# A change to a kernel

A Trainium2 kernel in Tile for eight cores. Each change is traced through the code before it is run; then its result is given, and at the end why.

## The inputs

From the reference program:

~~~python
kernel_name = 'mk_early_fusion_d1_tok_img768_r4_190a8d'
~~~

The reference program's inputs, by name, type and shape, before any split over the cores:

~~~text
x: bfloat16 [32, 3, 96, 96]
txt: bfloat16 [32, 128, 192]
L0_tok_W: bfloat16 [192, 768]
L0_tok_b: bfloat16 [192]
L0_tok_cls_tok: bfloat16 [1, 1, 192]
L0_tok_pos_emb: bfloat16 [1, 37, 192]
L0_attn_W_qkv: bfloat16 [192, 4608]
L0_attn_b_qkv: bfloat16 [4608]
L0_attn_W_proj: bfloat16 [1536, 192]
L0_attn_b_proj: bfloat16 [192]
L0_ffn_gate_w: bfloat16 [8, 192]
L0_ffn_w13: bfloat16 [8, 1024, 192]
L0_ffn_w2: bfloat16 [8, 192, 512]
L0_ffn_norm_w: bfloat16 [8, 192]
~~~

## The kernel

This version passes the check below. Parts that the changes do not touch are left out, as marked.

~~~python
import contextlib
import ml_dtypes
import numpy as np
import concourse.bass as bass
import concourse.tile as tile
from concourse import mybir
F32 = mybir.dt.float32
F16 = mybir.dt.float16
BF16 = mybir.dt.bfloat16
AF = mybir.ActivationFunctionType
ALU = mybir.AluOpType
AX = mybir.AxisListType
PSUM = bass.MemoryType.PSUM
DRAM = bass.MemoryType.DRAM
D = 192
T = 165
NI = 37
NX = 128
# ... lines 19 to 25 stand in the diff
        "x": (c8, None, None, None),
        "txt": (c8, None, None),
        "L0_ffn_w13": (c8, None, None),
        "L0_ffn_w2": (c8, None, None),
        "L0_ffn_norm_w": (c8, None),
    }
def kernel(tc, ins, outs):
    nc = tc.nc
    out = outs[0]
    groups = [list(range(8))]
    k = np.arange(128)[:, None]
    m = np.arange(128)[None, :]
    one = np.ones((128, 128))
    selm = np.zeros((128, 4 * NI))
    for c in range(4 * NI):
# ... lines 41 to 48 stand in the diff
    with contextlib.ExitStack() as st:
        sm = st.enter_context(tc.tile_pool(name="small", bufs=4))
        cp = st.enter_context(tc.tile_pool(name="const", bufs=1))
        dr = st.enter_context(tc.tile_pool(name="dram", bufs=1, space=DRAM))
        pbig = st.enter_context(tc.tile_pool(name="pbig", bufs=3, space=PSUM))
        pe_ = st.enter_context(tc.tile_pool(name="pe", bufs=2, space=PSUM))
        stw = st.enter_context(contextlib.ExitStack())
        w1 = stw.enter_context(tc.tile_pool(name="work1", bufs=1))
        wk = stw.enter_context(tc.tile_pool(name="work", bufs=2))
        stp = stw.enter_context(contextlib.ExitStack())
        pro = stp.enter_context(tc.tile_pool(name="pro", bufs=1, side="right"))
        def big():
            return pbig.tile([128, 1024], F32, name="big")
        warm = cp.tile([128, 512], BF16, name="warm")
        nc.vector.memset(warm[:], 0.0)
        idb = cp.tile([128, 128], BF16, name="idb")
# ... lines 65 to 69 left out
        txt = pro.tile([NX, 4, D], BF16, name="txt")
        nc.scalar.dma_start(out=txt[:], in_=ins["txt"].rearrange("b t d -> t b d"))
        W = ins["L0_attn_W_qkv"]
        bq = ins["L0_attn_b_qkv"][:].unsqueeze(0)
        wA = [w1.tile([128, 1536], BF16, name=f"wA{c}") for c in range(3)]
# ... lines 75 to 84 left out
        cst = cp.tile([128, NCST], F16, name="cst")
# ... lines 86 to 89 left out
        bproj = w1.tile([128, D], BF16, name="bproj")
        nc.sync.dma_start(out=bproj[:], in_=ins["L0_attn_b_proj"][:].unsqueeze(0).to_broadcast([128, D]))
# ... lines 92 to 94 left out
        nw = ins["L0_ffn_norm_w"][0].unsqueeze(1)
# ... lines 96 to 98 left out
        gate8 = pro.tile([8, D], BF16, name="gate8")
        nc.gpsimd.dma_start(out=gate8[:], in_=ins["L0_ffn_gate_w"][:, :])
        mhalf = cp.tile([128, 4], F32, name="mhalf")
        nc.vector.memset(mhalf[:], -0.5)
        ebase = cp.tile([128, 4], F32, name="ebase")
        nc.vector.memset(ebase[:], float(np.e))
        pT = w1.tile([96, 2368], BF16, name="pT")[0:48, :].rearrange("p (a b) -> p a b", a=16)
        nc.vector.memset(pT[:, :, 0:4 * NI:NI], 0.0)
        mv1 = cp.tile([128, 6, 2], F32, name="mv1")
        nc.vector.memset(mv1[:], 1.0)
        mv2 = cp.tile([128, 6, 2], F32, name="mv2")
        nc.vector.memset(mv2[:], 1.0)
        a16s = []
        for i in range(2):
# ... lines 113 to 127 stand in the diff
                nc.tensor.matmul(wps[:, 0:512], warm[:, 0:128], warm[:], start=True, stop=True)
        keep_warm(12)
        tr = pro.tile([96, 2, 16, 3, 16], BF16, name="ew1")
        wt = w1.tile([96, 16, D], BF16, name="wp")[0:48]
        xr = pro.tile([96, 4, 6, 48], BF16, name="ew0")
# ... lines 133 to 136 left out
        def xflip(b, eng):
            pp = pe_.tile([48, 6, 96], BF16, name="pE")
            for gx in range(6):
                nc.tensor.transpose(pp[:, gx, :], xr[:, b, gx, :], idb[0:96, 0:96])
            o0 = b * NI + 1
            eng(pT[:, :, o0:o0 + 36].rearrange("p py (gy gx) -> p py gy gx", gx=6),
# ... lines 143 to 149 stand in the diff
                for py in range(16):
                    nc.tensor.transpose(pp[:, py, 0:96], tr[:, i, py].rearrange("e c px -> e (c px)"), idb[0:96, 0:96])
                nc.vector.tensor_copy(wt[:, 0:8, i * 96:(i + 1) * 96], pp[:, 0:8, 0:96])
                nc.scalar.copy(wt[:, 8:16, i * 96:(i + 1) * 96], pp[:, 8:16, 0:96])
# ... lines 154 to 160 stand in the diff
            nc.tensor.matmul(po[0:nt, 0:D], selb[:, c0:c0 + nt], tab[:], start=False, stop=True)
            h_ = pro.tile([128, D], F32, name=f"himg{i}")
            nc.scalar.copy(h_[0:nt, :], po[0:nt, 0:D])
            hsrc[4 + i] = h_
        def stats(h, nt, mv):
            bs = sm.tile([128, 6], F32, name="bs")
            nc.vector.bn_stats(bs[0:nt, :], h[0:nt, :])
            nc.vector.bn_aggr(mv[0:nt, :], bs[0:nt, :])
        def rsq(dst, src, mu=None, nb=None):
            t_ = sm.tile([128, 4], F32, name="lnt")
            n_ = dst.shape[1]
            nc.gpsimd.tensor_scalar(t_[:, 0:n_], src, 1e-5, None, op0=ALU.add)
            nc.gpsimd.tensor_tensor(dst, t_[:, 0:n_], mhalf[:, 0:n_], op=ALU.pow)
            nc.vector.scalar_tensor_tensor(nb, mu, -1.0, dst, op0=ALU.mult, op1=ALU.mult)
# ... lines 175 to 177 left out
        def transp(hl, nt):
            pp = pbig.tile([128, 3, 128], F16, name="big")
            for c in range(3):
                nc.tensor.transpose(pp[:, c, 0:nt], hl[0:nt, c * 128:(c + 1) * 128], cm_(0, nt, nt))
            return pp
        hnT = [w1.tile([128, 3, T], F16, name=f"hnT{b}") for b in range(4)]
        hnI = w1.tile([128, 2, 4 * NI], F16, name="hnI")
        hres = [None] * 6
        hls = {}
        def ln1a(i):
            nt = ntok[i]
            h = hsrc[i]
            hn = wk.tile([128, D], F32, name="hn")
            hl = wk.tile([128, 384], F16, name="hl")
            nc.scalar.activation(hl[0:nt, 0:192], h[0:nt, :], AF.Identity, bias=nb1t[0:nt, i:i + 1], scale=rs1[i][0:nt, :])
            nc.vector.tensor_scalar(hn[0:nt, :], h[0:nt, :], mv1[0:nt, i, 0:1], rs1[i][0:nt, :], op0=ALU.subtract, op1=ALU.mult)
            hilo(hn, nt, hl)
            nc.vector.memset(hl[0:nt, 255:256], 1.0)
            hls[i] = hl
        def ln1b(i):
            nt = ntok[i]
            pp = transp(hls[i], nt)
# ... lines 200 to 208 stand in the diff
            hr = cp.tile([128, D], F32, name=f"hres{i}")
            nc.gpsimd.tensor_tensor(hr[0:nt, :], hsrc[i][0:nt, :], bproj[0:nt, :], op=ALU.add)
            hres[i] = hr
        rs1t = cp.tile([128, 6], F32, name="rs1t")
        nb1t = cp.tile([128, 6], F32, name="nb1t")
        rs1 = [rs1t[:, i:i + 1] for i in range(6)]
        def rsq1(i0, i1):
            rsq(rs1t[:, i0:i1], mv1[:, i0:i1, 1], mv1[:, i0:i1, 0], nb1t[:, i0:i1])
        wpair = [None] * 2
        def dup(c):
            nc.vector.tensor_copy(wB[c][64:127, :], wB[c][0:63, :])
            if c < 2:
                wpair[c] = []
                for i, w_ in enumerate((wA[c], wB[c])):
                    t_ = w1.tile([128, 4, 2, 64], BF16, name=f"wbp{c}{i}")
                    nc.vector.tensor_copy(t_[:].rearrange("p s g d -> p g s d"),
                                          w_[:].rearrange("p (g s d) -> p g s d", g=2, s=4)[:, :, :, 128:192])
                    wpair[c].append(t_)
        vd = [dr.tile([T, 1536], F16, name=f"vd{b}") for b in range(4)]
        vsbs = {}
        def vproj(i, hfs=(0, 1)):
            nt = ntok[i]
            if hfs[0] == 0:
                vsbs[i] = w1.tile([128, 1536], F16, name="vsb")
            vsb = vsbs[i]
            for hf in hfs:
# ... lines 235 to 241 stand in the diff
                eng(vsb[0:nt, hf * 768:(hf + 1) * 768].rearrange("p (a b) -> p a b", a=2),
                    pv[0:nt, :].rearrange("p (a b) -> p a b", a=2)[:, :, 0:384])
            if hfs[-1] == 0:
                return
            if i < 4:
# ... lines 247 to 253 stand in the diff
            v0 = wk.tile([83, 8, D], F16, name="v0")
            v1 = wk.tile([82, 8, D], F16, name="v1")
            nc.sync.dma_start(out=v0[:], in_=rows[0:83])
            nc.sync.dma_start(out=v1[:], in_=rows[83:165])
            vt[b] = (v0, v1)
# ... lines 259 to 261 left out
        def qkproj(b, res):
            rhs_h = [hnT[b][:, kt, :] for kt in range(3)]
            qa = [wk.tile([128, ROWS], F16, name=f"qa{i}") for i in range(2)]
            qb = wk.tile([128, ROWS], F16, name="qb")
            ka = [wk.tile([128, ROWS], F16, name=f"ka{i}") for i in range(2)]
            kb = wk.tile([128, ROWS], F16, name="kb")
            res.extend([(qa[0], ka[0]), (qa[0], ka[1]), (qa[1], ka[0]), (qb, kb)])
# ... lines 269 to 272 left out
            def lo_op(out_, pin, hi_):
                pend.append(lambda: nc.vector.tensor_sub(out_, pin, hi_))
            def chunk_a(which, g):
                dst = (qa, ka)[which]
                wk3 = (wA[which], wB[which], wA[which])
                ps = big()
                p4 = ps[:].rearrange("p (s t) -> p s t", s=4)
                for s4 in range(4):
                    c0 = (g * 4 + s4) * D
                    for kt in range(3):
                        nc.tensor.matmul(p4[:, s4, 0:T], wk3[kt][:, c0:c0 + 128], rhs_h[kt], start=(kt == 0), stop=(kt == 2))
                pin = p4[:, :, 0:T].rearrange("p s t -> p t s")
                nc.scalar.activation(v4(dst[0][:], g), pin, AF.Identity)
                flush()
                lo_op(v4(dst[1][:], g), pin, v4(dst[0][:], g))
            def chunk_b(which):
                ps = big()
                p4 = ps[:].rearrange("p (s t) -> p s t", s=4)
                for s4 in range(4):
                    for kt in range(3):
                        lw = wpair[which][kt % 2][:, s4].rearrange("p g d -> p (g d)")
                        nc.tensor.matmul(p4[:, s4, 0:T], lw, rhs_h[kt], start=(kt == 0), stop=(kt == 2))
                hi = (qb, kb)[which]
                flush()
                for g in range(2):
                    pin = p4[g * 64:(g + 1) * 64, :, 0:T].rearrange("p s t -> p t s")
                    (nc.vector.tensor_copy if which and g else nc.scalar.copy)(v4(hi[0:64, :], g), pin)
# ... lines 300 to 306 stand in the diff
            yield
            chunk_a(1, 1)
            yield
            chunk_b(0)
            yield
            chunk_a(0, 0)
            yield
            chunk_a(0, 1)
# ... lines 315 to 321 stand in the diff
                self.b, self.hp, self.pairs = b, hp, pairs
                self.a16 = a16s[hp % 2]
                self.nm = sm.tile([83, 4], F32, name="nm")
                self.ss = sm.tile([83, 4], F32, name="ss")
            def energy(self, ih):
                h = self.hp * 2 + ih
                nm, a16 = self.nm, self.a16
                pE = pe_.tile([83, 2, T], F32, name="pE")
                for j in range(2):
                    q0 = h * T + j * 82
                    for n_, (q_, k_) in enumerate(self.pairs):
                        nc.tensor.matmul(pE[:, j, :], q_[:, q0:q0 + 83], k_[:, h * T:(h + 1) * T], start=(n_ == 0), stop=(n_ == 3))
                nc.vector.tensor_reduce(nm[:, 2 * ih:2 * ih + 2], pE[:], axis=AX.X, op=ALU.max, negate=True)
# ... lines 335 to 345 stand in the diff
                    for u in range(4):
                        c0 = (u // 2) * T + (u % 2) * 82
                        nc.tensor.matmul(pA[:, kt, c0:c0 + 83], self.a16[:, u, kt * 83:kt * 83 + 83], self.dg[:, u, :], start=True, stop=True)
                self.at = wk.tile([83, 2, 2 * T], F16, name="at")
                nc.scalar.activation(self.at[:], pA[:, :, 0:2 * T], AF.Copy, scale=RSC)
            def av(self):
                b, hp = self.b, self.hp
                pO = big()[0:96, :].rearrange("p (k c) -> p k c", k=2)
                for dh in range(2):
                    for ih in range(2):
                        for kt in range(2):
                            kk = 83 - kt
# ... lines 358 to 366 stand in the diff
            n_ = 0
            for s in range(8):
# ... lines 369 to 378 stand in the diff
            stats(hres[i], nt, mv2[:, slot[i], :])
        ealls = [cp.tile([128, 8, n_], F16, name=f"eall{n}") for n, n_ in enumerate((1024, 1024, 768))]
        gT = cp.tile([128, 2, 8], BF16, name="gT")
        def experts():
            nwf = pro.tile([128, 2], F32, name="nwf")
            nc.vector.tensor_copy(nwf[:], nwa[:])
            ews = [pro.tile([128, n_], F16, name=f"ew{n}") for n, n_ in enumerate((1024, 1024, 768))]
            for a in range(2):
                ppa = pbig.tile([128, 4, 128], BF16, name="big")
                for c in range(4):
                    nc.tensor.transpose(ppa[:, c, :], w13s[:, a * 4 + c, 0:128], idb[:])
                nc.scalar.activation(ews[0][:, a * 512:(a + 1) * 512], ppa[:].rearrange("p a b -> p (a b)"), AF.Copy, scale=nwf[:, 0:1])
                yield
            pw2 = pbig.tile([128, 4, D], BF16, name="big")
# ... lines 393 to 396 left out
            yield
# ... lines 398 to 400 left out
            for a in range(2):
                ppb = pbig.tile([128, 4, 128], BF16, name="big")
                for c in range(4):
                    nc.tensor.transpose(ppb[:, c, :], w13d[:, a * 4 + c, :, :].rearrange("p a b -> p (a b)"), idb[:])
                nc.scalar.activation(ews[1][:, a * 512:(a + 1) * 512], ppb[:].rearrange("p a b -> p (a b)"), AF.Copy, scale=nwf[:, 1:2])
                yield
            yield
            for n in (0, 2, 1):
                with tc.collective(replica_groups=groups, shared_outs=[ealls[n][:]], sems=1) as cc:
                    (rs_,) = cc.sems
                    cc.remote_dma_broadcast_einops(ealls[n][:], ews[n][:], remote_sem=rs_, repeat="R p f -> S p R f")
                    cc.wait_inc(rs_, 16, acquire=[ealls[n][:]])
# ... lines 413 to 416 left out
            pg = pbig.tile([128, 2, 8], BF16, name="big")
            for a in range(2):
                nc.tensor.transpose(pg[:, a, :], g8[:, a, :], idb[0:8, 0:8])
            nc.vector.tensor_copy(gT[:], pg[:])
        lsc = cp.tile([128, 6], F32, name="lsc")
# ... lines 422 to 428 stand in the diff
            s0 = slot[tl[0]]
            sl = slice(s0, s0 + n_)
            var = mv2[:, sl, 1]
            rstd = sm.tile([128, 4], F32, name="rstd2")[:, 0:n_]
            nb = sm.tile([128, 4], F32, name="nb2")
            q = sm.tile([128, 4, 4], F32, name="q4")
            q0, q1, q2, q3 = (q[:, c, 0:n_] for c in range(4))
            G = nc.gpsimd
            G.tensor_scalar(q3, var, 1e-5, None, op0=ALU.add)
            G.tensor_tensor(rstd, q3, mhalf[:, 0:n_], op=ALU.pow)
            G.tensor_tensor(q0, rstd, rstd, op=ALU.mult)
            G.tensor_tensor(q0, q0, var, op=ALU.mult)
            G.tensor_scalar(q1, q0, 4.0, 1e-6, op0=ALU.mult, op1=ALU.add)
            G.tensor_tensor(q2, q1, mhalf[:, 0:n_], op=ALU.pow)
            yield
            yield
            yield
            zsc = sm.tile([128, 4], F32, name="zsc")
# ... lines 447 to 455 stand in the diff
                    zhl[i] = cp.tile([128, 384], F16, name=f"zhl{i}")
                    nc.scalar.activation(zhl[i][0:nt, 0:192], hres[i][0:nt, :], AF.Identity, bias=nb[0:nt, a:a + 1], scale=zsc[0:nt, a:a + 1])
                    nc.vector.tensor_scalar(z[0:nt, :], hres[i][0:nt, :], mv2[0:nt, s0 + a, 0:1], zsc[0:nt, a:a + 1], op0=ALU.subtract, op1=ALU.mult)
                    zz.append((z, nt, zhl[i]))
                for a_ in zz:
                    hilo(*a_)
                yield
            yield
            if g == 1:
                yield
            for a in range(n_):
                i = tl[a]
                nt = ntok[i]
                pp = transp(zhl[i], nt)
                nc.scalar.copy(zT[g][:, :, a * 128:a * 128 + nt], pp[:, :, 0:nt])
                if a % 2:
                    yield
            if g == 1:
                yield
            pl = big()
            for a in range(n_):
                for kt in range(3):
                    nc.tensor.matmul(pl[:, a * 8:a * 8 + 8], zT[g][:, kt, a * 128:(a + 1) * 128], gT[:, kt % 2, :], start=(kt == 0), stop=(kt == 2))
            yield
            def bc(ap):
                return ap.to_broadcast([128, n_, 8])
            lg = sm.tile([128, 4, 8], F32, name="lg")[:, 0:n_, :]
            nc.vector.tensor_tensor(lg, pl[:, 0:8 * n_].rearrange("p (a e) -> p a e", e=8), bc(lsc[:, sl].unsqueeze(2)), op=ALU.mult)
            m8 = sm.tile([128, 4, 8], F32, name="m8")
            for a in range(n_):
                nc.vector.max(m8[:, a, :], lg[:, a, :])
            nc.vector.tensor_tensor(sel[:, sl, :], lg, bc(m8[:, 0:n_, 1:2]), op=ALU.is_ge)
            dd = sm.tile([128, 4], F32, name="dd")[:, 0:n_]
            nc.vector.tensor_tensor(dd, m8[:, 0:n_, 1], m8[:, 0:n_, 0], op=ALU.subtract)
# ... lines 490 to 496 stand in the diff
            if g == 1:
                yield
                counts()
                yield
                positions()
                yield
            is1 = sm.tile([128, 4, 8], F32, name="is1")[:, 0:n_, :]
            nc.vector.tensor_tensor(is1, lg, bc(m8[:, 0:n_, 0:1]), op=ALU.is_ge)
            w1_ = sm.tile([128, 4], F32, name="w1")[:, 0:n_]
            w2_ = sm.tile([128, 4], F32, name="w2")[:, 0:n_]
            nc.vector.tensor_scalar(w1_, ex, 1.0, None, op0=ALU.add)
            nc.vector.reciprocal(w1_, w1_)
            nc.vector.tensor_tensor(w2_, w1_, ex, op=ALU.mult)
            nc.vector.tensor_tensor(w1_, w1_, w2_, op=ALU.subtract)
            nc.vector.tensor_tensor(is1, is1, bc(w1_.unsqueeze(2)), op=ALU.mult)
            wg = wgt[:, sl, :]
# ... lines 513 to 519 stand in the diff
        msk = cp.tile([128, 8], F32, name="msk")
        cw = cp.tile([128, 6, 8], F32, name="cw")
        pid = nc.vector.partition_id()
        nc.vector.tensor_copy(msk[:], cst[:, bass.ds(NCST - 8 - pid, 8)])
        def counts():
            pc = big()
            for n_, i in enumerate(order):
                nc.tensor.matmul(pc[:, 0:8], cm_(2, ntok[i], 128), sel[0:ntok[i], slot[i], :], start=(n_ == 0), stop=(n_ == 5))
            nc.vector.tensor_copy(cnt[:], pc[:, 0:8])
            with tc.collective(replica_groups=groups, shared_outs=[call[:]], sems=1) as cc:
                (rs_,) = cc.sems
                cc.remote_dma_broadcast_einops(call[:], cnt[:], remote_sem=rs_, repeat="R p f -> S p R f")
                cc.wait_inc(rs_, 16, acquire=[call[:]])
# ... lines 533 to 546 stand in the diff
                    nc.tensor.matmul(pl_[:, sl:sl + 8], cm_(ci, kk, 128), sel[0:kk, slot[src], :], start=(n_ == 0), stop=(n_ == len(terms) - 1))
            nc.vector.tensor_copy(posl[:], pl_[:, 0:48].rearrange("p (a e) -> p a e", e=8))
        def combine_weights():
            cmk = cp.tile([128, 8, 8], F32, name="cmk")
            nc.vector.tensor_mul(cmk[:], call[:], msk[:].unsqueeze(2).to_broadcast([128, 8, 8]))
            off = cp.tile([128, 8], F32, name="off")
            nc.vector.tensor_reduce(off[:], cmk[:].rearrange("p r e -> p e r"), axis=AX.X, op=ALU.add)
            nc.vector.tensor_tensor(posl[:], posl[:], off[:].unsqueeze(1).to_broadcast([128, 6, 8]), op=ALU.add)
            nc.vector.scalar_tensor_tensor(cw[:], posl[:], CAP, wgt[:], op0=ALU.is_lt, op1=ALU.mult)
            sx = cp.tile([128, 6], F32, name="sx")
            nc.vector.tensor_reduce(sx[:], cw[:], axis=AX.X, op=ALU.add)
            nc.vector.tensor_tensor(sx[:], sx[:], lsc[:], op=ALU.mult)
            for i in order:
                nt = ntok[i]
                nc.vector.scalar_tensor_tensor(hres[i][0:nt, :], zhl[i][0:nt, 0:192], sx[0:nt, slot[i]:slot[i] + 1], hres[i][0:nt, :], op0=ALU.mult, op1=ALU.add)
# ... lines 562 to 571 stand in the diff
        wp = w1.tile([96, 16, D], BF16, name="wp")
        nc.sync.dma_start(out=wp[:], in_=ins["L0_attn_W_proj"].rearrange("(a p) d -> p a d", p=96))
        w13s = pro.tile([128, 8, D], BF16, name="w13s")
        nc.sync.dma_start(out=w13s[:], in_=ins["L0_ffn_w13"][0].rearrange("(a p) d -> p a d", p=128))
        dup(2)
        for i in range(1, 4):
            stats(hsrc[i], 128, mv1[:, i, :])
        vproj(0, (0,))
        stats(hsrc[4], ntok[4], mv1[:, 4, :])
        rsq1(4, 5)
        ln1a(4)
        vproj(0, (1,))
        keep_warm(4)
        dup(1)
# ... lines 586 to 604 stand in the diff
                un = Unit(b, hp, allpairs[b])
                un.energy(0)
                if b < 3:
                    if hp == 0:
# ... lines 609 to 785 stand in the diff
~~~

## The check

Each version is built for the chip and then run in the instruction-level simulator with its race detector on. The run must end, and the outputs must be finite and agree with the reference within bounds. A version can fail by a data race, a semaphore race, a deadlock, NaN or inf, wrong values, a read of memory that it has not written, or a refusal by the build. The simulator fills memory that was never written with NaN and refuses most reads of bytes that still belong to an earlier tile. Tile gives a tile its slot at its first write; tiles of one tag take their slots in the order in which the code first writes them, while other ready work may be reordered; a deadlock over slots is found when the kernel is built.

## Change 1, to the kernel above

~~~diff
--- before.py
+++ after.py
@@ -19,7 +19,7 @@
 CAP = 1650.0
 ROWS = 8 * T
 RSC = float(1.0 / np.sqrt(np.float32(192.0)))
-HOLD = 4
+TANH_EXPERTS = 4
 def input_shard_spec():
     c8 = ("core_a", "core_b", "hbm")
     return {
@@ -41,8 +41,7 @@
         selm[c % NI, c] = 1.0
         selm[NI if c % NI == 0 else NI + 1, c] = 1.0
     pmv = np.tile(np.concatenate([np.ones(8), np.zeros(8)])[None, :], (128, 1))
-    cst_np = np.concatenate([k == m, k < m, one, (k < NI) * one, (k < 2 * NI) * one, (m >= NI) * one, (m >= 2 * NI) * one,
-                             selm, pmv], axis=1).astype(np.float16)
+    cst_np = np.concatenate([k == m, k < m, one, (k < NI) * one, (m >= NI) * one, selm, pmv], axis=1).astype(np.float16)
     NCST = cst_np.shape[1]
     cst_d = nc.inline_tensor(cst_np, name="cst16")
     idb_d = nc.inline_tensor(np.eye(128).astype(ml_dtypes.bfloat16), name="cstid")
@@ -113,15 +112,16 @@
             t_ = w1.tile([83, 4, 166], F16, name=f"a16_{i}")
             nc.vector.memset(t_[:, :, 165:166], 0.0)
             a16s.append(t_)
-        zT = [cp.tile([128, 3, n_], F16, name=f"zT{n_}") for n_ in (512, 256)]
-        nc.gpsimd.memset(zT[0][:, :, 495:512], 0.0)
-        nc.gpsimd.memset(zT[1][:, :, 165:256], 0.0)
+        zT = [cp.tile([128, 3, 384], F16, name=f"zT{n_}") for n_ in range(2)]
+        for t_ in zT:
+            nc.gpsimd.memset(t_[:, :, 2 * T:384], 0.0)
         idn = cst[:, 0:128]
         selb = pro.tile([NI + 2, 4 * NI], BF16, name="selb")
         def cm_(i, rows, cols):
             return cst[0:rows, i * 128:i * 128 + cols]
-        ntok = [NX] * 4 + [3 * NI, NI]
-        st.enter_context(tc.manual_schedule(engines={mybir.EngineType.PE, mybir.EngineType.Activation, mybir.EngineType.DVE, mybir.EngineType.Pool}))
+        ntok = [NX] * 4 + [2 * NI] * 2
+        man = contextlib.ExitStack()
+        man.enter_context(tc.manual_schedule(engines={mybir.EngineType.PE, mybir.EngineType.Activation, mybir.EngineType.DVE, mybir.EngineType.Pool}))
         def keep_warm(n):
             wps = big()
             for _ in range(n):
@@ -143,7 +143,6 @@
                 pp[:].rearrange("p gx (gy py) -> p py gy gx", py=16))
         xflip(0, nc.scalar.copy)
         xflip(1, nc.vector.tensor_copy)
-        xflip(2, nc.scalar.copy)
         def wflip():
             for i in range(2):
                 pp = pbig.tile([48, 16, 128], BF16, name="big")
@@ -154,7 +153,7 @@
         hsrc = [txt[:, b, :] for b in range(4)] + [None, None]
         def tokens(i):
             nt = ntok[4 + i]
-            c0 = 3 * NI * i
+            c0 = 2 * NI * i
             po = big()
             for c in range(16):
                 nc.tensor.matmul(po[0:nt, 0:D], pT[:, c, c0:c0 + nt], wt[:, c, :], start=(c == 0), stop=False)
@@ -200,9 +199,9 @@
             if i < 4:
                 nc.scalar.copy(hnT[i][:, :, NI:T], pp[:, :, 0:nt])
             else:
-                c0 = (i - 4) * 3 * NI
+                c0 = (i - 4) * 2 * NI
                 for bl in range(nt // NI):
-                    nc.vector.tensor_copy(hnT[(i - 4) * 3 + bl][:, :, 0:NI], pp[:, :, bl * NI:(bl + 1) * NI])
+                    nc.vector.tensor_copy(hnT[(i - 4) * 2 + bl][:, :, 0:NI], pp[:, :, bl * NI:(bl + 1) * NI])
                 nc.scalar.copy(hnI[:, :, c0:c0 + nt], pp[:, 0:2, 0:nt])
         def residual(i):
             nt = ntok[i]
@@ -235,7 +234,7 @@
                 pv = big()
                 for c in range(2):
                     for kt in range(2):
-                        lw = hnI[:, kt, (i - 4) * 3 * NI:(i - 4) * 3 * NI + nt] if i >= 4 else hnT[i][:, kt, NI:T]
+                        lw = hnI[:, kt, (i - 4) * 2 * NI:(i - 4) * 2 * NI + nt] if i >= 4 else hnT[i][:, kt, NI:T]
                         c0 = (hf * 2 + c) * 384
                         nc.tensor.matmul(pv[0:nt, c * 512:c * 512 + 384], lw, (wA, wB)[kt][2][:, c0:c0 + 384], start=(kt == 0), stop=(kt == 1))
                 eng = nc.scalar.copy if hf else nc.vector.tensor_copy
@@ -247,7 +246,7 @@
                 nc.sync.dma_start(out=vd[i][NI:T, :], in_=vsb[0:nt, :])
             else:
                 for bl in range(nt // NI):
-                    nc.sync.dma_start(out=vd[(i - 4) * 3 + bl][0:NI, :], in_=vsb[bl * NI:(bl + 1) * NI, :])
+                    nc.sync.dma_start(out=vd[(i - 4) * 2 + bl][0:NI, :], in_=vsb[bl * NI:(bl + 1) * NI, :])
         vt = [None] * 4
         def vload(b):
             rows = vd[b][:].rearrange("t (s d) -> (t s) d", d=D).rearrange("(h r) d -> r h d", r=T)
@@ -300,7 +299,7 @@
                     if which == 0:
                         lo_op(v4(qb[64:128, :], g), pin, v4(hi[0:64, :], g))
                 if which == 1:
-                    nc.gpsimd.tensor_copy(kb[64:128, :], kb[0:64, :])
+                    nc.vector.tensor_copy(kb[64:128, :], kb[0:64, :])
             chunk_b(1)
             yield
             chunk_a(1, 0)
@@ -315,7 +314,7 @@
             flush()
             yield
         oT = [None] * 4
-        oI = w1.tile([96, 2, 3, 8 * NI], F16, name="oI")
+        oI = [w1.tile([96, 2, 2, 8 * NI], F16, name=f"oI{g}") for g in range(2)]
         last_exp = [None]
         class Unit:
             def __init__(self, b, hp, pairs):
@@ -335,11 +334,12 @@
                 for j in range(2):
                     u = 2 * ih + j
                     nc.scalar.activation(a16[:, u, 0:T], pE[:, j, :], AF.Exp, bias=nm[:, u:u + 1], accum_out=self.ss[:, u:u + 1])
+                    last_exp[0] = nc.cur_bb.bb.instructions[-1]
             def diag(self):
                 rr = sm.tile([83, 4], F32, name="rr")
                 nc.vector.reciprocal(rr[:], self.ss[:])
                 self.dg = wk.tile([83, 4, 83], F16, name="dg")
-                nc.gpsimd.tensor_tensor(self.dg[:], cm_(0, 83, 83).unsqueeze(1).to_broadcast([83, 4, 83]), rr[:].unsqueeze(2).to_broadcast([83, 4, 83]), op=ALU.mult)
+                nc.vector.tensor_tensor(self.dg[:], cm_(0, 83, 83).unsqueeze(1).to_broadcast([83, 4, 83]), rr[:].unsqueeze(2).to_broadcast([83, 4, 83]), op=ALU.mult)
             def flip(self):
                 pA = big()[0:83, :].rearrange("p (k c) -> p k c", k=2)
                 for kt in range(2):
@@ -358,9 +358,9 @@
                             nc.tensor.matmul(pO[:, dh, ih * T:(ih + 1) * T], vt[b][kt][:, hp * 2 + ih, dh * 96:(dh + 1) * 96],
                                              self.at[0:kk, kt, ih * T:(ih + 1) * T], start=(kt == 0), stop=(kt == 1))
                 nc.vector.tensor_copy(oT[b][:, :, hp * 2 * T:(hp * 2 + 2) * T], pO[:, :, 0:2 * T])
-                if hp == 0 and b < 3:
-                    nc.gpsimd.tensor_copy(oI[:, :, b, :], oT[b][:, :, 0:8 * NI])
-        slot = {0: 0, 1: 1, 2: 2, 4: 3, 3: 4, 5: 5}
+                if hp == 0:
+                    nc.gpsimd.tensor_copy(oI[b // 2][:, :, b % 2, :], oT[b][:, :, 0:8 * NI])
+        slot = {0: 0, 1: 1, 4: 2, 2: 3, 3: 4, 5: 5}
         def proj(i):
             nt = ntok[i]
             pP = big()
@@ -369,10 +369,8 @@
                 for dh in range(2):
                     if i < 4:
                         lw = oT[i][:, dh].rearrange("p (t s) -> p t s", s=8)[:, NI:T, s]
-                    elif i == 4:
-                        lw = oI[:, dh].rearrange("p b (t s) -> p (b t) s", s=8)[:, :, s]
                     else:
-                        lw = oT[3][:, dh].rearrange("p (t s) -> p t s", s=8)[:, 0:NI, s]
+                        lw = oI[i - 4][:, dh].rearrange("p b (t s) -> p (b t) s", s=8)[:, :, s]
                     nc.tensor.matmul(pP[0:nt, 0:D], lw, wp[:, s * 2 + dh, :], start=(n_ == 0), stop=(n_ == 15))
                     n_ += 1
             nc.vector.tensor_add(hres[i][0:nt, :], pP[0:nt, 0:D], hres[i][0:nt, :])
@@ -422,7 +420,7 @@
         zhl = [None] * 6
         sel = cp.tile([128, 6, 8], F16, name="sel")
         wgt = cp.tile([128, 6, 8], F32, name="wgt")
-        tiles_of = [(0, 1, 2, 4), (3, 5)]
+        tiles_of = [(0, 1, 4), (2, 3, 5)]
         def gating(g):
             tl = tiles_of[g]
             n_ = len(tl)
@@ -447,9 +445,9 @@
             nc.vector.scalar_tensor_tensor(zsc[:, 0:n_], q2, 2.0, rstd, op0=ALU.mult, op1=ALU.mult)
             nc.vector.scalar_tensor_tensor(lsc[:, sl], q1, 0.5, q2, op0=ALU.mult, op1=ALU.mult)
             nc.vector.scalar_tensor_tensor(nb[:, 0:n_], mv2[:, sl, 0], -1.0, zsc[:, 0:n_], op0=ALU.mult, op1=ALU.mult)
-            for a0 in range(0, n_, 2):
+            for a0 in range(n_):
                 zz = []
-                for a in (a0, a0 + 1):
+                for a in (a0,):
                     i = tl[a]
                     nt = ntok[i]
                     z = wk.tile([128, D], F32, name="hn")
@@ -490,7 +488,6 @@
             ex = sm.tile([128, 4], F32, name="ex")[:, 0:n_]
             if g == 0:
                 nc.scalar.activation(ex, dd, AF.Exp)
-                last_exp[0] = nc.cur_bb.bb.instructions[-1]
             else:
                 nc.gpsimd.tensor_tensor(ex, ebase[:, 0:n_], dd, op=ALU.pow)
             yield
@@ -513,7 +510,7 @@
             nc.vector.tensor_tensor(wg, sel[:, sl, :], bc(w2_.unsqueeze(2)), op=ALU.mult)
             nc.vector.tensor_tensor(wg, wg, is1, op=ALU.add)
             yield
-        order = [0, 1, 2, 4, 3, 5]
+        order = [0, 1, 4, 2, 3, 5]
         cnt = cp.tile([128, 8], F32, name="cnt")
         call = cp.tile([128, 8, 8], F32, name="call")
         posl = cp.tile([128, 6, 8], F32, name="posl")
@@ -533,14 +530,14 @@
         def positions():
             pl_ = big()
             for i in order:
-                if i < 3:
-                    terms = [(2, b2) for b2 in range(i)] + [(1, i), ((3, 4, 2)[i], 4)]
-                elif i == 4:
-                    terms = [(5, 0), (6, 1), (1, 4)]
-                elif i == 3:
-                    terms = [(2, 0), (2, 1), (2, 2), (2, 4), (2, 5), (1, 3)]
-                else:
-                    terms = [(2, 0), (2, 1), (2, 2), (2, 4), (1, 5)]
+                terms = {
+                    0: [(1, 0), (3, 4)],
+                    1: [(2, 0), (1, 1), (2, 4)],
+                    4: [(4, 0), (1, 4)],
+                    2: [(2, 0), (2, 1), (2, 4), (1, 2), (3, 5)],
+                    3: [(2, 0), (2, 1), (2, 4), (2, 2), (1, 3), (2, 5)],
+                    5: [(2, 0), (2, 1), (2, 4), (4, 2), (1, 5)],
+                }[i]
                 sl = slot[i] * 8
                 for n_, (ci, src) in enumerate(terms):
                     kk = ntok[src]
@@ -562,10 +559,76 @@
         def step(*gens):
             for g_ in gens:
                 next(g_, None)
+        def run(gen):
+            for _ in gen:
+                pass
+        N2 = 2 * T
+        mines = []
+        every = []
+        held = {}
+        ov = out.rearrange("(r b) t d -> b t r d", b=4)
+        def accumulate(eng, g, e, a, src):
+            i = tiles_of[g][a]
+            nt = ntok[i]
+            dst = hres[i][0:nt, :] if e < 7 else mines[g][0:nt, a, :]
+            eng.scalar_tensor_tensor(dst, src[0:nt, :], cw[0:nt, slot[i], e:e + 1], hres[i][0:nt, :], op0=ALU.mult, op1=ALU.add)
+        def gu_step(g, e, j, act):
+            ps = big()
+            for gu in range(2):
+                for kt in range(2):
+                    c0 = gu * 512 + j * 128
+                    nc.tensor.matmul(ps[:, gu * 512:gu * 512 + N2], ealls[kt][:, e, c0:c0 + 128], zT[g][:, kt, 0:N2], start=(kt == 0), stop=(kt == 1))
+            sg = fp.tile([128, N2], F16, name="sg")
+            if g == 0 and e < TANH_EXPERTS:
+                th = fp.tile([128, N2], F32, name="th")
+                nc.scalar.activation(th[:], ps[:, 0:N2], AF.Tanh, scale=0.5)
+                nc.vector.scalar_tensor_tensor(sg[:], th[:], 1.0, ps[:, 0:N2], op0=ALU.add, op1=ALU.mult)
+                nc.vector.scalar_tensor_tensor(act[:, j, :], sg[:], 0.5, ps[:, 512:512 + N2], op0=ALU.mult, op1=ALU.mult)
+            else:
+                if any(x is last_exp[0] for x in nc.cur_bb.bb.instructions):
+                    with tc.issue_after(last_exp[0]):
+                        nc.scalar.activation(sg[:], ps[:, 0:N2], AF.Silu)
+                else:
+                    nc.scalar.activation(sg[:], ps[:, 0:N2], AF.Silu)
+                nc.vector.tensor_mul(act[:, j, :], sg[:], ps[:, 512:512 + N2])
+        def down(g, e, act):
+            if g == 0:
+                held[e] = f1.tile([128, 3, D], F16, name=f"m16_{e}")
+            for al in ((0, 1), (2,)):
+                pm_ = pe_.tile([128, len(al), D], F32, name="pE")
+                nt = ntok[tiles_of[g][al[0]]]
+                for a in al:
+                    for j in range(4):
+                        nc.tensor.matmul(pm_[0:nt, a - al[0], :], act[:, j, a * 128:a * 128 + nt], ealls[2][:, e, j * D:(j + 1) * D], start=(j == 0), stop=(j == 3))
+                if g == 0:
+                    nc.scalar.copy(held[e][0:nt, al[0]:al[-1] + 1, :], pm_[0:nt])
+                else:
+                    for a in al:
+                        accumulate(nc.vector, g, e, a, pm_[:, a - al[0], :])
+        def gather(g):
+            with tc.collective(replica_groups=groups, shared_outs=[every[g][:]], sems=1) as cc:
+                (rs_,) = cc.sems
+                cc.remote_dma_broadcast_einops(every[g][:].rearrange("p r a d -> p r (a d)"), mines[g][:].rearrange("p a d -> p (a d)"), remote_sem=rs_, repeat="R p f -> S p R f")
+                cc.wait_inc(rs_, 16, acquire=[every[g][:]])
+            for bl in range(2):
+                b = 2 * g + bl
+                nc.sync.dma_start(out=ov[b, NI:T], in_=every[g][:, :, bl, :])
+                nc.sync.dma_start(out=ov[b, 0:NI], in_=every[g][bl * NI:(bl + 1) * NI, :, 2, :])
+        def ffn(g):
+            last = None
+            for e in range(8):
+                act = fp.tile([128, 4, N2], F16, name="act")
+                for j in range(4):
+                    gu_step(g, e, j, act)
+                    if j == 1 and last is not None:
+                        down(*last)
+                    yield
+                last = (g, e, act)
+            down(*last)
         stats(hsrc[0], 128, mv1[:, 0, :])
         wflip()
         rsq1(0, 1)
-        nc.vector.tensor_copy(selb[:], cst[0:NI + 2, 896:896 + 4 * NI])
+        nc.vector.tensor_copy(selb[:], cst[0:NI + 2, 640:640 + 4 * NI])
         ln1a(0)
         tokens(0)
         ln1b(0)
@@ -586,19 +649,27 @@
         ln1b(4)
         dup(0)
         rsq1(1, 4)
+        man.close()
         allpairs = [[], [], [], []]
-        for _ in qkproj(0, allpairs[0]):
-            pass
+        run(qkproj(0, allpairs[0]))
         ln1a(1)
         vproj(4)
         vload(0)
         ln1b(1)
+        xflip(2, nc.scalar.copy)
         xflip(3, nc.scalar.copy)
         ex_ = experts()
         gate0 = gating(0)
         gate1 = gating(1)
+        ffnA = ffn(0)
         prev = None
         for b in range(4):
+            if b == 3:
+                run(ex_)
+                run(gate0)
+                stp.close()
+                fp = st.enter_context(tc.tile_pool(name="ffn", bufs=2, side="right", reuse_waits="tile"))
+                f1 = st.enter_context(tc.tile_pool(name="ffn1", bufs=1, side="right", reuse_waits="tile"))
             oT[b] = wk.tile([96, 2, ROWS], F16, name="oT")
             nq = qkproj(b + 1, allpairs[b + 1]) if b < 3 else None
             for hp in range(4):
@@ -609,177 +680,91 @@
                         vproj(b + 1, (0,))
                     else:
                         step(nq)
+                else:
+                    step(ffnA)
                 if prev is not None:
                     prev.flip()
-                if b == 3 and hp == 3:
-                    step(gate0)
                 un.energy(1)
                 if b < 3:
                     if hp == 0:
                         residual(b)
-                    if hp == 3:
-                        step(nq)
                         vproj(b + 1, (1,))
-                        vload(b + 1)
+                        if b != 1:
+                            vload(b + 1)
                     else:
                         step(nq)
-                elif hp == 1:
-                    step(gate0, gate0)
-                elif hp >= 2:
-                    step(gate0)
+                    if b == 2:
+                        step(gate0)
+                else:
+                    step(ffnA)
                 un.diag()
+                if b == 3:
+                    step(ffnA)
                 if prev is not None:
                     prev.av()
-                if b == 3:
+                if b == 0:
                     if hp == 0:
+                        tokens(1)
+                    elif hp == 1:
+                        stats(hsrc[5], ntok[5], mv1[:, 5, :])
+                        rsq1(5, 6)
+                        ln1a(2)
+                    elif hp == 2:
+                        ln1b(2)
+                        ln1a(5)
+                    else:
+                        ln1b(5)
+                elif b == 1:
+                    if hp == 0:
+                        ln1a(3)
                         residual(4)
+                    elif hp == 1:
+                        vproj(5)
+                        vload(2)
+                        proj(0)
+                    elif hp == 2:
+                        ln1b(3)
+                    else:
                         residual(3)
                         residual(5)
+                elif b == 2:
+                    if hp == 0:
+                        proj(1)
+                        proj(4)
+                    step(gate0, gate0)
+                else:
+                    if hp == 1:
                         proj(2)
-                        proj(4)
-                    step(gate0)
-                    if hp == 2:
-                        step(gate0)
-                elif hp == 1 and b > 0:
-                    proj(b - 1)
-                if b == 0:
-                    if hp == 1:
-                        tokens(1)
                     elif hp == 2:
-                        ln1a(2)
-                        stats(hsrc[5], NI, mv1[:, 5, :])
-                        rsq1(5, 6)
-                    elif hp == 3:
-                        ln1b(2)
-                if b == 1:
-                    if hp == 0:
-                        ln1a(5)
-                    elif hp == 1:
-                        ln1b(5)
-                    elif hp == 2:
-                        ln1a(3)
-                    elif hp == 3:
-                        ln1b(3)
-                        vproj(5)
+                        proj(5)
+                    step(ffnA)
                 if (b == 0 and hp > 0) or b == 1:
                     step(ex_)
                 prev = un
-        step(ex_)
-        stp.close()
-        fp = st.enter_context(tc.tile_pool(name="ffn", bufs=2, side="right", reuse_waits="tile"))
-        f1 = st.enter_context(tc.tile_pool(name="ffn1", bufs=1, side="right", reuse_waits="tile"))
-        ov = out.rearrange("(r b) t d -> b t r d", b=4)
-        mines = []
-        held_ops = []
-        def accumulate(g, e, a0, src):
-            tl = tiles_of[g]
-            for a in (a0, a0 + 1):
-                i = tl[a]
-                nt = ntok[i]
-                dst = hres[i][0:nt, :] if e < 7 else mines[g][0:nt, a, :]
-                nc.vector.scalar_tensor_tensor(dst, src[0:nt, a - a0, :], cw[0:nt, slot[i], e:e + 1], hres[i][0:nt, :], op0=ALU.mult, op1=ALU.add)
-        acc2 = {}
-        def held_add(g, e, a0, src):
-            tl = tiles_of[g]
-            for a in (a0, a0 + 1):
-                i = tl[a]
-                nt = ntok[i]
-                sc = cw[0:nt, slot[i], e:e + 1]
-                if e == 0:
-                    acc2[i] = f1.tile([128, D], F32, name=f"acc{i}")
-                    nc.scalar.activation(acc2[i][0:nt, :], src[0:nt, a - a0, :], AF.Copy, scale=sc)
-                else:
-                    tm = fp.tile([128, D], F32, name="tm")
-                    nc.scalar.activation(tm[0:nt, :], src[0:nt, a - a0, :], AF.Copy, scale=sc)
-                    nc.gpsimd.tensor_tensor(acc2[i][0:nt, :], acc2[i][0:nt, :], tm[0:nt, :], op=ALU.add)
-        def gu_step(g, e, j, act):
-            N = (495, 165)[g]
-            ps = big()
-            for gu in range(2):
-                for kt in range(2):
-                    c0 = gu * 512 + j * 128
-                    nc.tensor.matmul(ps[:, gu * 512:gu * 512 + N], ealls[kt][:, e, c0:c0 + 128], zT[g][:, kt, 0:N], start=(kt == 0), stop=(kt == 1))
-            sg = fp.tile([128, N], F16, name="sg")
-            nc.scalar.activation(sg[:], ps[:, 0:N], AF.Silu)
-            nc.vector.tensor_mul(act[:, j, :], sg[:], ps[:, 512:512 + N])
-        def down(g, e, act):
-            tl = tiles_of[g]
-            nl = len(tl)
-            for a0 in range(0, nl, 2):
-                pm_ = pe_.tile([128, 2, D], F32, name="pE")
-                for a in (a0, a0 + 1):
-                    nt = ntok[tl[a]]
-                    for j in range(4):
-                        nc.tensor.matmul(pm_[0:nt, a - a0, :], act[:, j, a * 128:a * 128 + nt], ealls[2][:, e, j * D:(j + 1) * D], start=(j == 0), stop=(j == 3))
-                if g == 0 and e < HOLD:
-                    m16 = f1.tile([128, 2, D], F16, name=f"m16_{e}_{a0}")
-                    if a0 + 2 == nl:
-                        nt = ntok[tl[a0 + 1]]
-                        nc.scalar.copy(m16[:, 0, :], pm_[:, 0, :])
-                        nc.scalar.copy(m16[0:nt, 1, :], pm_[0:nt, 1, :])
-                    else:
-                        nc.scalar.copy(m16[:], pm_[:])
-                    held_ops.append((g, e, a0, m16))
-                else:
-                    accumulate(g, e, a0, pm_)
-        every = [None, None]
-        def gather(g):
-            nl = len(tiles_of[g])
-            with tc.collective(replica_groups=groups, shared_outs=[every[g][:]], sems=1) as cc:
-                (rs_,) = cc.sems
-                cc.remote_dma_broadcast_einops(every[g][:].rearrange("p r a d -> p r (a d)"), mines[g][:].rearrange("p a d -> p (a d)"), remote_sem=rs_, repeat="R p f -> S p R f")
-                cc.wait_inc(rs_, 16, acquire=[every[g][:]])
-            for bl in range(nl - 1):
-                b = 3 * g + bl
-                nc.sync.dma_start(out=ov[b, NI:T], in_=every[g][:, :, bl, :])
-                nc.sync.dma_start(out=ov[b, 0:NI], in_=every[g][bl * NI:(bl + 1) * NI, :, nl - 1, :])
-        def ffn():
-            last = None
-            for g in range(2):
-                for e in range(8):
-                    act = fp.tile([128, 4, (495, 165)[g]], F16, name="act")
-                    for j in range(4):
-                        gu_step(g, e, j, act)
-                        if j == 1 and last is not None:
-                            down(*last)
-                            if last[:2] == (0, 7):
-                                gather(0)
-                        if g == 0 and e == HOLD and j == 0:
-                            combine_weights()
-                        if g == 0 and e >= HOLD and held_ops and (e, j) > (HOLD, 0):
-                            held_add(*held_ops.pop(0))
-                        if g == 0 and e == 7 and j == 2:
-                            for i in tiles_of[0]:
-                                nt = ntok[i]
-                                nc.vector.tensor_add(hres[i][0:nt, :], hres[i][0:nt, :], acc2[i][0:nt, :])
-                        yield
-                    last = (g, e, act)
-            down(*last)
-            gather(1)
-        while True:
-            try:
-                next(gate0)
-            except StopIteration:
-                break
-        ffn_ = ffn()
-        step(ffn_)
+            if nq is not None:
+                run(nq)
+        step(ffnA)
         prev.flip()
-        step(ffn_)
+        step(ffnA, ffnA)
         prev.av()
-        step(ffn_)
-        proj(5)
+        step(ffnA)
         proj(3)
-        step(ffn_, gate1)
-        for n_ in range(12):
-            step(ffn_, gate1)
         for _ in gate1:
-            pass
+            step(ffnA)
         stw.close()
         f2 = st.enter_context(tc.tile_pool(name="ffn2", bufs=1))
-        for g2 in range(2):
-            nl2 = len(tiles_of[g2])
-            mines.append(f2.tile([128, nl2, D], BF16, name=f"mine{g2}"))
-            nc.gpsimd.memset(mines[g2][:, nl2 - 1, :], 0.0)
-            every[g2] = f2.tile([128, 8, nl2, D], BF16, name=f"every{g2}")
-        for _ in ffn_:
-            pass
+        for g in range(2):
+            mines.append(f2.tile([128, 3, D], BF16, name=f"mine{g}"))
+            nc.gpsimd.memset(mines[g][:, 2, :], 0.0)
+            every.append(f2.tile([128, 8, 3, D], BF16, name=f"every{g}"))
+        run(ffnA)
+        combine_weights()
+        for e in range(8):
+            for a in range(3):
+                accumulate(nc.gpsimd, 0, e, a, held[e][:, a, :])
+        ffnB = ffn(1)
+        for _ in range(12):
+            step(ffnB)
+        gather(0)
+        run(ffnB)
+        gather(1)
~~~

### Trace

1. The diff, in order.
- `HOLD` goes and `TANH_EXPERTS = 4` comes in. The constant table loses two 128-column blocks, so `selm` starts at column 640.
- `zT` becomes two [128, 3, 384] tiles. `ntok` becomes 128 ×4, 74, 74. Manual scheduling moves to `man`, closed before the unit loop.
- Image indices use 2 * NI. The copy to `kb[64:128]` and the `dg` product move to VectorE. `oI` becomes two tiles.
- `slot` and `order` become 0, 1, 4, 2, 3, 5, and `tiles_of` becomes (0, 1, 4), (2, 3, 5). `proj`, the `gating` z loop and `positions` follow.
- The FFN helpers are rewritten (`held`, `accumulate`, `gu_step`, `down`, `gather`) and `fp`/`f1` open at b == 3.
- The unit loop's schedule of `proj`, `ln1a/b`, `vload`, `gate0`, `ex_` and `ffnA` is new, and so is the tail.

2. Constant blocks. The order is now 0: k==m, 1: k<m, 2: one, 3: k<NI, 4: m>=NI, then `selm` at 5 × 128 = 640. `selb` reads 640 up to 788, which matches. `positions` uses 1, 2, 3 and 4. For tile 4, `(4, 0)` adds all of text 0 to columns m >= 37, the second batch's images. For tile 0, `(3, 4)` adds only the first 37 image rows. For tile 1, `(2, 4)` adds all 74. Tiles 2, 3 and 5 repeat this with bases 0, 1 and 4. The order is consistent.

3. `zT` coverage. In group 0, tile a = 2 is tile 4 with nt = 74 and fills columns 256 to 330. `memset(t_[:, :, 2 * T:384])` fills 330 to 384. The matmul that takes `a * 128:(a + 1) * 128` reads 256 to 384. `gu_step` reads 0 to 330. Nothing unwritten is read.

4. `oI` and attention. `av` copies `oT[b][:, :, 0:8 * NI]`, 296 columns, after hp == 0 has written 330. `proj(4)` needs `oI[0]` for b = 0 and 1; the second copy comes in `prev.av()` at b = 1, hp = 1, and `proj(4)` is at b = 2. `proj(5)` at b = 3, hp = 2 follows the b = 3 copy made at hp = 1. `proj(1)` at b = 2, hp = 0 follows `prev.av()` for unit (1, 3). These reads are fed.

5. V and hn order. `vload(1)` at b = 0, hp = 0 follows `vproj(4)` and `vproj(1, (1,))`. `vload(2)` stands behind `vproj(5)` at b = 1, hp = 1, with `vproj(2, (1,))` at hp = 0. `hnT[2]` gets text from `ln1b(2)` and images from `ln1b(5)`, both in b = 0, and `qkproj(2)` starts at b = 1, hp = 1. `vload(3)` is coded before the last `av` on v(1). Its DMA waits on the slot, but that `av` needs nothing from the DMA, so no cycle forms.

6. Does `gating(0)` begin after the statistics it reads? The printed body goes `tl`, `n_`, `s0`, `sl`, `var = mv2[:, sl, 1]`, then the Pool chain to `G.tensor_tensor(q2, q1, mhalf[:, 0:n_], op=ALU.pow)`, and only then the first `yield`. So the first `next` issues the whole rstd chain. With `slot` = {0: 0, 1: 1, 4: 2}, `sl` is 0 to 3, covering tiles 0, 1 and 4.

7. Who writes those slots? `stats(hres[i], nt, mv2[:, slot[i], :])` at the end of `proj(i)`; before that only `nc.vector.memset(mv2[:], 1.0)`. `proj(0)` is at b = 1, hp = 1, and `proj(1)` and `proj(4)` are in the last block of b = 2, hp = 0.

8. The first `gate0` step, by hand at b = 2, hp = 0: energy(0), `vproj(3, (0,))`, `prev.flip()`, energy(1), `residual(2)`, `vproj(3, (1,))`, `vload(3)`, then `if b == 2:` / `step(gate0)`. That test sits outside the `hp == 0` / `else` pair, so it fires at hp = 0. Next come `un.diag()`, `prev.av()`, and only then `proj(1)`, `proj(4)`, `step(gate0, gate0)`. The first step thus precedes both `proj` calls in program order.

9. Does anything recompute the chain? Steps 2 and 3 of the generator only pass the empty yields. Step 4, at hp = 1, computes `zsc` from the old `q2` and `rstd`, `lsc` from the old `q1` and `q2`, and `nb` from the now fresh mean. `run(gate0)` recomputes nothing. The stale scale therefore persists.

10. What do the stale values do? For slots 1 and 2, var = 1.0: rstd ≈ 1, q0 ≈ 1, q1 ≈ 4, q2 ≈ 0.5, zsc ≈ 1, lsc ≈ 1. So z for tiles 1 and 4 is h − mean instead of (h − mean)/std up to the second norm. It enters `zT[0]`, hence the FFN, the logits and `hres` through `sx`. The effective residual factor is lsc·zsc = 1 in place of 1/std. Each token's std differs from 1, and image tokens come from a patch projection plus attention, where nothing sets it near 1. Everything stays finite.

11. Could this be reported as a race or an unwritten read instead? `mv2` was filled by the memset, so the read is initialised. The `proj` write comes later in program order, and Tile orders a later write behind the earlier read, even with scheduling free after `man.close()`. So neither report follows; only the values are wrong.

12. Remaining places. `gate0`'s `pl` matmul at b = 2, hp = 2 needs `gT`, from step 7 of `experts`; seven steps fall in b = 0 (three) and b = 1 (four). Lines 413 to 416 are left out, so whether `gT` is done by then rests partly on them.

13. Pools: at b == 3, `run(ex_)`, `run(gate0)` and `stp.close()` precede `fp`. All `residual` calls, which read `txt` and `himg`, lie earlier. `f1` holds 8 × 1152 bytes. `oI` grows by 1184 bytes. Growth is small.

14. PSUM: `pm_` takes [128, 2, 192] fp32, 1536 bytes, within one 2 KiB bank. `big` halves start at column 512, and N2 = 330 stays within each bank. `accumulate` on Pool reads `held`, `cw` and `hres`, all SBUF, so the Trainium skill's PSUM page, which bars GpSimd from PSUM, is respected. Whether the builder accepts `scalar_tensor_tensor` on Pool is not shown by the printed lines.

15. `issue_after(last_exp[0])` points back to an earlier Exp on the same engine, so it adds a forward edge only. `gate1` starts after `proj(3)`, with `proj(2)` and `proj(5)` earlier, so group 1's statistics are fresh.

16. Weighing. The certain fault is step 8: the variances of tiles 1 and 4 are read before they are computed, on every schedule, since the dependencies preserve that order. A builder refusal of the Pool instruction is possible but unsupported. The forecast is a run that ends, with finite outputs that disagree with the reference on the tokens of batches 0 and 1.

Verdict before the run: it gives wrong values (chance of passing: 8 in 100).

### Result

The version was refused by the build.

~~~text
ValueError: I-2652: Engine Pool is invalid for TensorScalarPtr instruction. Must be DVE. A scalar_tensor_tensor runs only on the Vector engine (DVE), and the compiler refuses the program. Use nc.vector.scalar_tensor_tensor
~~~

## Trying a fix

The message refuses a `scalar_tensor_tensor`, built as TensorScalarPtr, on Pool and asks for DVE. The change gives `accumulate` an engine argument; the tail passes `nc.gpsimd`, 8 experts times 3 tiles, so all 24 group 0 updates are illegal. `down` already passes `nc.vector`. The tail call must name that engine too; the operands and their order can stay. Step 14 only left this acceptance open. Steps 6 to 8 name a separate fault that the refusal hid: at b = 2, hp = 0 the first `step(gate0)` reads `mv2` slots 1 and 2 before `proj(1)` and `proj(4)` write them. The early step has to be skipped at hp 0; the two steps after both `proj` calls then start the generator with complete statistics.

~~~diff
--- before.py
+++ after.py
@@ -694,5 +694,5 @@
                     else:
                         step(nq)
-                    if b == 2:
+                    if b == 2 and hp > 0:
                         step(gate0)
                 else:
@@ -762,5 +762,5 @@
         for e in range(8):
             for a in range(3):
-                accumulate(nc.gpsimd, 0, e, a, held[e][:, a, :])
+                accumulate(nc.vector, 0, e, a, held[e][:, a, :])
         ffnB = ffn(1)
         for _ in range(12):
~~~

All 24 updates now use the engine that the message demands, and the statistics precede the chain. `gate0` takes 11 steps in b = 2 instead of 12, and `run(gate0)` finishes it before `ffnA` starts. No tile grows. Its `gT` matmul moves to hp = 3, later than before. The remaining risk is a further fault behind the build refusal, such as slot order around the early `vload(3)` or space in the pools; a pass is somewhat likelier than not. Chance of passing: 66 in 100.

The patched version passed the check.

The pass confirms that the build accepts the 24 updates on VectorE and that the moved `gate0` step breaks nothing. The patch cures the refusal. It gives up Pool as the engine of the group 0 accumulation and one early `gate0` step. The two hunks were not tested apart, so the run does not prove that the stale variances would have failed the check; the patched version was not run on a chip.

## Why change 1 failed

The rule comes from the message: `scalar_tensor_tensor` exists only on the Vector engine, wherever its operands lie. Before the change, `accumulate` itself wrote `nc.vector.scalar_tensor_tensor`, and `held_add` used Pool only for a `tensor_tensor` add.

The second fault has its own rule: Tile keeps a read that is coded before a write ahead of that write, so a generator's first `next` has to stand after the code that computes what it reads. The kernel before the change first stepped `gate0` after `proj(2)` and `proj(4)`.

On a chip. The build refuses this version, so no program exists and nothing reaches a chip.

The trace in hindsight. Step 14 went wrong. It reached the very operation and closed it with "Whether the builder accepts `scalar_tensor_tensor` on Pool is not shown by the printed lines", after testing only that the operands lie in SBUF. Step 16 then called a refusal "possible but unsupported" and ranked it below the values, although a build refusal precedes any run.

The printed kernel held a clue, not a proof: in `rsq` two lines use `nc.gpsimd`, yet the next is `nc.vector.scalar_tensor_tensor(nb, mu, -1.0, dst, ...)`. `gating` likewise runs its chain on `G` and turns to `nc.vector` for `zsc`, `lsc` and `nb`. Every earlier printed use is on VectorE.

The stale variance of steps 6 to 10 follows from the printed order, and the patched version lacks it. Its effect on the outputs was never run, because the refusal came first.

To carry over. When a change passes the engine as an argument or moves an operation to Pool, check each instruction name against that engine as well as its operands' memory: a `scalar_tensor_tensor` is refused on Pool, while the `tensor_tensor` and constant-scalar `tensor_scalar` forms printed here are built there.
